# A change to a kernel

A Trainium2 kernel in raw Bass. Each change is traced through the code before it is run; then its result is given, and at the end why.

## The inputs

The reference program's inputs, by name, type and shape:

~~~text
x: float32 [4, 128, 64, 160]
L0_conv_w1: float32 [128, 128]
L0_conv_b1: float32 [128]
L0_conv_g1: float32 [128]
L0_conv_be1: float32 [128]
L0_conv_m1: float32 [128]
L0_conv_v1: float32 [128]
L0_conv_off_w: float32 [27, 256, 3, 3]
L0_conv_off_b: float32 [27]
L0_conv_dcn_w: float32 [128, 128, 3, 3]
L0_conv_dcn_b: float32 [128]
L0_conv_g2: float32 [128]
L0_conv_be2: float32 [128]
L0_conv_m2: float32 [128]
L0_conv_v2: float32 [128]
L1_conv_kernel_td: float32 [128, 1, 9, 128]
L1_conv_kernel_dt: float32 [128, 1, 9, 128]
L1_conv_kernel_lr: float32 [128, 1, 9, 128]
L1_conv_kernel_rl: float32 [128, 1, 9, 128]
~~~

## The kernel

This version passes the check below. Parts that the changes do not touch are left out, as marked.

~~~python
from contextlib import ExitStack
import numpy as np
import concourse.bass as bass
from concourse import mybir
F32 = mybir.dt.float32
F32R = mybir.dt.float32r
I32 = mybir.dt.int32
U32 = mybir.dt.uint32
ALU = mybir.AluOpType
ACT = mybir.ActivationFunctionType
B, C, H, W = 4, 128, 64, 160
WP = W + 2
P = 128
PIX = H * WP
TILES = PIX // P
GROUPS = TILES // 3
GW = 3 * P
TAPS = 9
TG = 24
FLIP = TG * 512
FEAT = (H + 2) * WP + 2
# ... lines 22 to 25 left out
CH = 27
BR = 4
BANDS = H // BR
SH, SW = H + 8, W + 8
XR = 8
FREE = 1
# ... lines 32 to 34 left out
def shape_constants():
    c = np.zeros((P, N_CONST), np.float32)
    at = 0
# ... lines 38 to 53 left out
def build(nc, x, consts, params, w1t, offw, offb, dcnw, sweepw, out):
# ... lines 55 to 63 left out
    with ExitStack() as ctx:
        def sb(name, shape, dt=F32):
            return ctx.enter_context(nc.sbuf_tensor(name, shape, dt))
        def sem(name):
            return ctx.enter_context(nc.semaphore(name))
# ... lines 69 to 75 left out
        at = 0
# ... lines 77 to 86 left out
        select = cst[0:96, at:at + 3 * CH].rearrange("p (a o) -> p a o", a=3)
        inv1, inv2, c1, c2 = (bn[:, k:k + 1] for k in (2, 3, 4, 5))
        stat = sb("stat", [P, 2 * BANDS, 6])
        mv = sb("mv", [P, 2])
        dev = sb("dev", [P, 4])
        norm = sb("norm", [P, 2, 2])
        SHARED = 5920
        arena = sb("arena", [P, FLIP + FEAT + SHARED])
        def carve(start):
            at = [start]
            def part(n):
                a = arena[:, at[0]:at[0] + n]
                at[0] += n
                assert at[0] <= FLIP + FEAT + SHARED
                return a
            return part
        part = carve(0)
        flip = part(FLIP)
        feat = part(FEAT)
        raw = part(4 * BR * WP).rearrange("p (s r w) -> p s r w", s=4, w=WP)
        fband = part(2 * BR * W).rearrange("p (s r w) -> p s r w", s=2, w=W)
        stage = part(2 * 512).rearrange("p (s n) -> p s n", s=2)
        tband = part(2 * 512).rearrange("p (s t c) -> p s t c", s=2, c=C)
        part = carve(FLIP + FEAT)
        ysb = part(GW + 2)
        off = part(CH * 27).rearrange("p (t o) -> p t o", o=27)
        pyx = part(CH * 18)
        fl_f = part(CH * 18)
        gt = part(CH * 18)
        mask = part(CH * 9)
        wa = part(CH * 9)
        wb = part(CH * 9)
        wout = part(CH * 36)
        ridx = part(CH * 9)
# ... lines 121 to 135 stand in the diff
        res = sb("res", [P, 3, 2, P])
        pre = sb("pre", [P, 3, P])
        mid = sb("mid", [P, 3, P])
        samp = sb("samp", [P, 3, 3, P])
        def bank(name, shape):
            return ctx.enter_context(nc.psum_tensor(name, shape, F32))
        pt = [bank(f"pt{u}", [P, 512]) for u in range(3)]
# ... lines 143 to 149 stand in the diff
        raw_in = [sem(f"raw_in{s}") for s in range(4)]
        raw_used = sem("raw_used")
        raw_saved = [sem(f"raw_saved{s}") for s in range(4)]
        stat_step = sem("stat_step")
        avg_mm = sem("avg_mm")
        std_done = sem("std_done")
        norm_ready = sem("norm_ready")
        flip_zero = sem("flip_zero")
        edges_zero = sem("edges_zero")
# ... lines 159 to 184 left out
        blended = sem("blended")
        pt_mm = sem("pt_mm")
        samp_ready = sem("samp_ready")
        acc_mm = sem("acc_mm")
        pre_ready = sem("pre_ready")
        pre_sum = sem("pre_sum")
        mid_ready = sem("mid_ready")
        mid_saved = [sem(f"mid_saved{s}") for s in range(3)]
        wstage_in = sem("wstage_in")
        wstage_split = sem("wstage_split")
# ... lines 195 to 208 stand in the diff
        V_STEPS, H_STEPS = H - 1, W - 1
        NXR = H // XR
        LAST = B * GROUPS
        def before(g, j):
            return (g, j - 1) if j else (g - 1, 2)
        def program(e, loop):
            def group(g, items=(), first=False, hooks=((), (), ())):
                for j in range(3):
                    if j < len(items):
                        items[j]()
                    if j == 2 and len(items) == 4:
                        items[3]()
                    e.tile(g, j, first and j == 0, first, hooks[j])
            def prepare_alone(b):
                e.begin(b)
                with loop(0, 2) as i:
# ... lines 225 to 227 left out
                with loop(0, 4) as i:
# ... lines 229 to 231 left out
                with loop(0, TG // 2) as i:
                    e.table_rows(b, i)
                e.offsets_begin(b)
                for c in range(3):
                    with loop(0, 9) as i:
# ... lines 237 to 239 left out
            def prepare_between(b, g0):
                e.begin(b)
                for i in range(2):
                    group(g0 + i, [lambda q=q: e.statistics(b, i, q) for q in range(4)], first=(g0 + i == 0))
                e.image_norm(b)
                with loop(0, 4) as i:
                    group(i + (g0 + 2), [lambda q=q: e.band(b, i, q) for q in range(2)])
                e.save_feat(b)
                with loop(0, 3) as i:
                    group(i + (g0 + 6), [lambda q=q: e.table_rows(b, 4 * i + q) for q in range(4)])
                e.offsets_begin(b)
                for c in range(3):
                    if (g0 + 9 + 3 * c) % GROUPS == 0:
                        e.gate((g0 + 9 + 3 * c) // GROUPS)
                    with loop(0, 3) as i:
                        group(i + (g0 + 9 + 3 * c), [lambda q=q: e.offsets(b, c, 3 * i + q) for q in range(3)])
                    if c:
# ... lines 257 to 268 stand in the diff
            for b in range(1, B):
                prepare_between(b, 18 * (b - 1))
                e.save_weights(b, 2)
            e.gate(2)
            e.gate(3)
            group(54)
            e.sweep_load(0)
            group(55)
            e.sweep_begin(0)
# ... lines 278 to 299 stand in the diff
            e.sweep_load(1)
# ... lines 301 to 317 stand in the diff
            return [9 * i // n for i in range(n)]
        class Idle:
            def nothing(self, *a):
                pass
            start = end = begin = statistics = image_norm = band = save_feat = table_rows = offsets = offsets_begin = nothing
            weights = save_weights = gate = tile = last_tile = sweep_load = sweep_begin = sweep_weights = nothing
            row_step = turn_corner = col_step = sweep_end = nothing
        def row_count(p, sweep, t):
            return t + (2 * p + sweep) * V_STEPS
        def col_count(p, sweep, t):
            return t + (2 * p + sweep - 2) * H_STEPS
        def row_at(sweep, t):
            return bass.ds(t + 5, 1) if sweep == 0 else bass.ds(t * -1 + (4 + H - 2), 1)
        def col_at(sweep, t):
            return bass.ds(t + 5, 1) if sweep == 2 else bass.ds(t * -1 + (4 + W - 2), 1)
        block = ctx.enter_context(nc.Block())
        @block.sync
        def _(sp):
            class Loads(Idle):
                def start(self):
                    for count in (feat_done, tband_ready, y_ready, off_done, sel_mm):
                        sp.sem_inc(count, FREE)
                    for count in (*raw_saved, *tband_saved, *out_saved, *mid_saved):
                        sp.sem_inc(count, 16 * FREE)
                    sp.dma_start(cst[:], consts).then_inc(const_in, 16)
                    sp.dma_start(prm[:], params).then_inc(const_in, 16)
                    sp.dma_start(w1_sb[:], w1t).then_inc(const_in, 16)
                    sp.dma_start(offw_sb[:], offw).then_inc(const_in, 16)
                    sp.dma_start(offb_sb[:], offb.partition_broadcast(P)).then_inc(const_in, 16)
                    sp.dma_start(dcn_sb[:], dcnw).then_inc(const_in, 16)
                    sp.wait_ge(zeroed, 1)
                    for corner, back in enumerate(BACKS):
                        for lo, hi in ((0, FRONT - back), (NTR - back, NTR)):
                            for r in range(lo, hi, P):
                                n = min(P, hi - r)
                                for rows, row0 in table_of:
                                    sp.dma_start(rows[row0 + r:row0 + r + n, corner * C:(corner + 1) * C],
                                                 tband[0:n, 0, 0]).then_inc(edge_saved, 16)
                def gate(self, b):
                    sp.wait_ge(wout_saved, 48 * (b + 1))
                    sp.wait_ge(iout_saved, 48 * (b + 1))
                    sp.wait_ge(feat_saved, 16 * (b + 1))
                    for s in range(4):
                        sp.wait_ge(raw_saved[s], 64 * (b + 1) + 16 * FREE)
                def store_mid(self, g, j):
                    sp.wait_ge(mid_ready, 3 * g + (j + 1))
                    sp.dma_start(mid_pos[:, bass.ds(g * GW + j * P, P)], mid[:, j, :]).then_inc(mid_saved[j], 16)
                def tile(self, g, j, first, first_group, hooks):
                    if not first_group:
                        sp.wait_ge(blended, 81 * g + 27 * (j - 2))
                    sp.dma_start(wts[:, j], wts_d[:, bass.ds(g * 108 + j * 36, 36)].rearrange("p (k c) -> p k c", c=4)).then_inc(wts_in[j], 16)
                    if not first_group:
                        sp.wait_ge(fetched[j], 144 * g)
                    sp.dma_start(idx[:, j], idx_d[:, bass.ds(g * 27 + j * 9, 9)]).then_inc(idx_in[j], 16)
                    if not first_group:
                        self.store_mid(g - 1, j)
                    sp.dma_start(res[:, j, 0, :], feat_pos[:, bass.ds(g * GW + j * P, P)]).then_inc(res_in[j], 16)
                    sp.dma_start(res[:, j, 1, :], x_pos[:, bass.ds(g * GW + j * P, P)]).then_inc(res_in[j], 16)
                def last_tile(self):
# ... lines 377 to 387 stand in the diff
                                sp.wait_ge(out_saved[s], 16 * i + 16 * ((NXR // 2) * (2 * p + im) + FREE))
                                sp.dma_start(xres[:, s], mid_img[:, 2 * p + im, bass.ds((2 * i + s) * XR, XR), 0:W]).then_inc(xres_in[s], 16)
                def end(self):
                    for s in range(2):
                        sp.wait_ge(out_saved[s], 16 * ((NXR // 2) * B + FREE))
            program(Loads(), sp.Fori)
        @block.gpsimd
        def _(pool):
            class Gathers(Idle):
                def start(self):
                    pool.memset(flip, 0.0).then_inc(flip_zero, 1)
                def gate(self, b):
# ... lines 400 to 402 left out
                    for s in range(2):
                        pool.wait_ge(tband_saved[s], 64 * (TG // 2) * (b + 1) + 16 * FREE)
                def tile(self, g, j, first, first_group, hooks):
                    pool.wait_ge(idx_in[j], 16 * g + 16)
                    if not first_group:
                        pool.wait_ge(pt_mm, 9 * g + (3 * j - 6))
                    pool.sem_inc(fetch_begun, 1)
                    for k in range(TAPS):
# ... lines 411 to 415 left out
        def _(pe):
# ... lines 417 to 421 left out
            def turn(g, j, u, first):
# ... lines 423 to 425 left out
                for k in range(3):
                    mm = pe.transpose(pt[u][:, k * P:(k + 1) * P], corners[:, j, 3 * u + k, 0:C], ident)
                mm.then_inc(pt_mm, 1)
            def product(g, j, u):
# ... lines 430 to 432 left out
                for k in range(3):
                    mm = pe.matmul(pacc[:, 0:P], dcn_sb[:, 3 * u + k, :], samp[:, u, k, :],
                                   start=(u == 0 and k == 0), stop=(u == 2 and k == 2))
                mm.then_inc(acc_mm, 1)
            class Products(Idle):
                def start(self):
                    pe.wait_ge(const_in, 96)
                def image_norm(self, b):
                    pe.wait_ge(off_done, GROUPS * b + FREE)
# ... lines 442 to 444 left out
                def band(self, b, i, q):
                    for s in range(2):
                        n = 4 * i + (BANDS * b + 2 * q + s)
                        pe.wait_ge(f_ready, n + 1)
                        pe.wait_ge(feat_done, n + FREE)
                        for h, ps in enumerate((pa, pb)):
                            mm = pe.matmul(ps[:, 0:2 * W], w1_sb[:], fband[:, s, 2 * h:2 * h + 2, :], start=True, stop=True)
                        mm.then_inc(feat_mm, 1)
                def save_feat(self, b):
                    pe.wait_ge(feat_done, BANDS * (b + 1) + FREE)
                def table_rows(self, b, m):
                    for s, ps in enumerate((pa, pb)):
                        pe.wait_ge(staged, 2 * m + (TG * b + s + 1))
                        pe.wait_ge(tband_ready, 2 * m + (TG * b + s + FREE - 1) if b else 2 * m + (s + FREE))
                        for t in range(4):
                            mm = pe.transpose(ps[:, t * P:(t + 1) * P], stage[:, s, t * P:(t + 1) * P], ident)
                        mm.then_inc(turned, 1)
                def offsets_begin(self, b):
                    pe.wait_ge(tband_ready, TG * (b + 1) + FREE)
                def offsets(self, b, c, i):
                    n = i + (GROUPS * b + 9 * c)
                    pe.wait_ge(y_ready, n + FREE)
                    for k in range(6):
                        src = (flip, feat)[k // 3]
                        mm = pe.matmul(pa[0:96, 0:GW + 2], offw_sb[:, k, :], src[:, bass.ds(i * GW + (9 * c * GW + (k % 3) * WP), GW + 2)],
                                       start=(k == 0), stop=(k == 5))
                    mm.then_inc(conv_mm, 1)
                    pe.wait_ge(y_ready, n + (1 + FREE))
                    pe.wait_ge(off_done, n + FREE)
                    for t in range(3):
                        for kx in range(3):
                            mm = pe.matmul(pb[:, t * CH:(t + 1) * CH], ysb[0:96, t * P + kx:t * P + kx + P], select[:, kx, :],
                                           start=(kx == 0), stop=(kx == 2))
                    mm.then_inc(sel_mm, 1)
                def tile(self, g, j, first, first_group, hooks):
                    lag = [] if first else [
                        (-0.5, lambda: turn(*before(g, j), 2, first_group and j == 1)),
                        (0.5, lambda: product(*before(g, j), 1)),
                        (1.5, lambda: product(*before(g, j), 2))]
# ... lines 484 to 490 stand in the diff
                def last_tile(self):
                    turn(LAST - 1, 2, 2, False)
                    product(LAST - 1, 2, 1)
                    product(LAST - 1, 2, 2)
                def sweep_begin(self, p):
                    pe.wait_ge(off_done, GROUPS * B + FREE)
# ... lines 497 to 524 stand in the diff
        def _(act):
            def root(n):
                act.wait_ge(stat_step, 5 * n + 4)
                act.activation(dev[:, 3:4], dev[:, 2:3], ACT.Sqrt).then_inc(std_done, 1)
            def scale_corner(g, j, u):
                if u == 0:
                    act.wait_ge(wts_in[j], 16 * g + 16)
                    act.wait_ge(fetched[j], 144 * g + 144)
                for k in range(3 * u, 3 * u + 3):
                    op = act.activation(corners[:, j, k, 0:C], corners[:, j, k, 0:C], ACT.Copy, scale=wts[:, j, k, 0:1])
                op.then_inc(scaled, 1)
            def keep_samples(g, j, u, first):
                act.wait_ge(pt_mm, 9 * g + (3 * j + u + 1))
                if not first:
                    act.wait_ge(acc_mm, 9 * g + (3 * j + u - 2))
                act.copy(samp[:, u].rearrange("p k n -> p (k n)"), pt[u][:, 0:3 * P]).then_inc(samp_ready, 1)
            def normalize(g, j, first_group):
                act.wait_ge(acc_mm, 9 * g + (3 * j + 3))
                if not first_group:
                    act.wait_ge(mid_ready, 3 * g + (j - 2))
                act.activation(pre[:, j], pacc[:, 0:P], ACT.Identity, bias=c2, scale=inv2).then_inc(pre_ready, 1)
            class Activations(Idle):
# ... lines 547 to 555 left out
                def load(self, b, at, q, second):
                    if second:
                        for s in range(2):
                            act.wait_ge(raw_saved[2 * q + s], 16 * at + 16 * (4 * b + FREE))
                    else:
                        act.wait_ge(raw_used, 4 * at + (16 * b + 2 * q + 1))
                    for s in range(2):
                        rows = bass.ds(at * 16 + (8 * q + 4 * s), BR)
                        act.dma_start(raw[:, 2 * q + s, :, 0:W], x[b, :, rows, :]).then_inc(raw_in[2 * q + s], 16)
# ... lines 565 to 601 left out
                def save_feat(self, b):
                    act.wait_ge(feat_done, BANDS * (b + 1) + FREE)
                    act.dma_start(feat_pos[:, b * PIX:(b + 1) * PIX], feat[:, WP + 1:WP + 1 + PIX]).then_inc(feat_saved, 16)
                    for s in range(2):
                        act.wait_ge(tband_saved[s], 64 * (TG // 2) * b + 16 * FREE)
                def table_rows(self, b, m):
                    for s, ps in enumerate((pa, pb)):
                        act.wait_ge(turned, 2 * m + (TG * b + s + 3))
                        act.wait_ge(tband_saved[s], 64 * m + (64 * (TG // 2) * b + 16 * FREE))
                        act.copy(tband[:, s].rearrange("p t c -> p (t c)"), ps[:, 0:512]).then_inc(tband_ready, 1)
                    for s in range(2):
                        act.wait_ge(tband_ready, 2 * m + (TG * b + s + 1 + FREE))
                        for corner, back in enumerate(BACKS):
                            table, row0 = table_of[b]
                            rows = table[bass.ds(m * 1024 + (row0 + FRONT - back + 512 * s), 512), corner * C:(corner + 1) * C]
                            act.dma_start(rows.rearrange("(t p) c -> p t c", p=P), tband[:, s]).then_inc(tband_saved[s], 16)
                def offsets(self, b, c, i):
                    n = i + (GROUPS * b + 9 * c)
                    act.wait_ge(conv_mm, n + 1)
                    act.wait_ge(sel_mm, n + FREE)
                    act.copy(ysb[0:96, :], pa[0:96, 0:GW + 2]).then_inc(y_ready, 1)
                def offsets_begin(self, b):
                    for s in range(2):
                        act.wait_ge(tband_saved[s], 64 * (TG // 2) * (b + 1) + 16 * FREE)
                    for s in range(4):
                        act.wait_ge(raw_saved[s], 64 * (b + 1) + 16 * FREE)
                def weights(self, b, c):
                    act.wait_ge(off_done, GROUPS * b + 9 * (c + 1) + FREE)
                    act.wait_ge(calc, 14 * (3 * b + c))
                    act.activation(mask.rearrange("p (t k) -> p t k", k=9), off[:, :, 18:27], ACT.Sigmoid).then_inc(mask_ready, 1)
                def save_weights(self, b, c):
                    act.wait_ge(wout_ready, 2 * (3 * b + c + 1))
                    t0 = b * TILES + c * CH
# ... lines 635 to 649 stand in the diff
                def sweep_load(self, p):
                    act.wait_ge(pads_zero, 1)
                    if p:
                        act.wait_ge(out_ready, 2 * NXR)
                    for j in range(3):
                        act.wait_ge(mid_saved[j], 16 * (2 * GROUPS * (p + 1) + FREE))
                    for im in range(2):
                        act.dma_start(state[:, im, 4:4 + H, 4:4 + W], mid_img[:, 2 * p + im, :, 0:W]).then_inc(state_in[im], 16)
                def sweep_begin(self, p):
                    for im in range(2):
                        root(B + 2 * p + im)
                        act.wait_ge(norm_ready, B + 2 * p + im + 1)
# ... lines 662 to 667 stand in the diff
                            for s in range(2):
                                act.wait_ge(out_ready, 2 * i + (NXR * (2 * p + im) + s + 1))
                                act.dma_start(out[2 * p + im, :, bass.ds((2 * i + s) * XR, XR), :], xres[:, s]).then_inc(out_saved[s], 16)
            program(Activations(), act.Fori)
        @block.vector
        def _(dve):
            def group_norm(n, im):
# ... lines 675 to 678 left out
                dve.tensor_tensor(dev[:, 0:1], mv[:, 0:1], pa[:, 0:1], ALU.subtract).then_inc(stat_step, 1)
                dve.wait_ge(stat_step, s0 + 2)
                dve.scalar_tensor_tensor(out=dev[:, 1:2], in0=dev[:, 0:1], scalar=dev[:, 0:1], in1=mv[:, 1:2],
                                         op0=ALU.mult, op1=ALU.add).then_inc(stat_step, 1)
                dve.wait_ge(avg_mm, 2 * n + 2)
                dve.tensor_scalar(dev[:, 2:3], pa[:, 1:2], EPS, None, ALU.add).then_inc(stat_step, 1)
# ... lines 685 to 687 left out
                dve.scalar_tensor_tensor(out=norm[:, im, 1:2], in0=pa[:, 0:1], scalar=-1.0, in1=norm[:, im, 0:1],
                                         op0=ALU.mult, op1=ALU.mult).then_inc(norm_ready, 1)
            def rows_and_weights(b, c):
# ... lines 691 to 697 left out
                link(dve.tensor_tensor(pyx.rearrange("p (t k v) -> p t k v", t=CH, v=2),
                                       off[:, :, 0:18].rearrange("p t (k v) -> p t k v", v=2),
                                       yx_of[:, c * CH:(c + 1) * CH, :].unsqueeze(2).to_broadcast([P, CH, TAPS, 2]), ALU.add))
# ... lines 701 to 714 left out
                dve.tensor_scalar(iout[:], ridx, float(table_of[b][1] + FRONT + WP + 1), None, ALU.add).then_inc(wout_ready, 1)
# ... lines 716 to 723 left out
                dve.tensor_tensor(wq[:, :, 0], wb, wq[:, :, 1], ALU.subtract).then_inc(wout_ready, 1)
                dve.wait_ge(wout_ready, 2 * (n + 1))
                dve.sem_inc(calc, 1)
            def finish_tile(g, j):
                dve.wait_ge(pre_ready, 3 * g + (j + 1))
                dve.wait_ge(res_in[j], 32 * g + 32)
                dve.tensor_tensor(pre[:, j], pre[:, j], res[:, j, 0], ALU.add).then_inc(pre_sum, 1)
                dve.wait_ge(pre_sum, 3 * g + (j + 1))
                dve.wait_ge(mid_saved[j], 16 * g + 16 * FREE)
                dve.scalar_tensor_tensor(out=mid[:, j], in0=pre[:, j], scalar=0.0, in1=res[:, j, 1],
                                         op0=ALU.max, op1=ALU.add).then_inc(mid_ready, 1)
            def blend(g, j, u, c):
                for k in range(3):
# ... lines 737 to 739 left out
                    dve.scalar_tensor_tensor(out=tap[:, 0:C], in0=tap[:, c * C:(c + 1) * C],
                                             scalar=wts[:, j, 3 * u + k, c:c + 1], in1=tap[:, 0:C],
                                             op0=ALU.mult, op1=ALU.add).then_inc(blended, 1)
            class Vectors(Idle):
                def start(self):
                    dve.memset(arena[:, FLIP + FEAT:FLIP + FEAT + SHARED], 0.0).then_inc(zeroed, 1)
                    dve.sem_inc(raw_used, 3)
                    dve.sem_inc(flipped, 2)
                    dve.sem_inc(turned, 2)
                    dve.wait_ge(const_in, 96)
                    pr = prm[:].rearrange("p (l v) -> p l v", v=5)
                    dve.tensor_scalar(bn[:, 0:2], pr[:, :, 4], EPS, None, ALU.add).then_inc(bn_step, 1)
                    dve.wait_ge(bn_step, 2)
                    dve.reciprocal(bn[:, 0:2], bn[:, 6:8]).then_inc(bn_step, 1)
                    dve.wait_ge(bn_step, 3)
                    dve.tensor_tensor(bn[:, 2:4], bn[:, 0:2], pr[:, :, 1], ALU.mult)
                    dve.tensor_tensor(bn[:, 6:8], pr[:, :, 0], pr[:, :, 3], ALU.subtract).then_inc(bn_step, 1)
                    dve.wait_ge(bn_step, 4)
                    for l in range(2):
                        op = dve.scalar_tensor_tensor(out=bn[:, 4 + l:5 + l], in0=bn[:, 6 + l:7 + l], scalar=bn[:, 2 + l:3 + l],
# ... lines 760 to 767 stand in the diff
                        for h in range(2):
                            op = dve.bn_stats(stat[:, bass.ds(16 * i + (4 * q + 2 * s + h), 1), :].rearrange("p a s -> p (a s)"),
                                              raw[:, 2 * (q % 2) + s, 2 * h:2 * h + 2, 0:W])
                        op.then_inc(raw_used, 1)
                def image_norm(self, b):
                    dve.wait_ge(raw_used, 16 * (b + 1) + 3)
# ... lines 774 to 778 left out
                def band(self, b, i, q):
                    for s in range(2):
                        dve.wait_ge(f_ready, 4 * i + (BANDS * b + 2 * q + s + 1))
                        rows = flip[:, bass.ds((i * 16 + (8 * q + 4 * s + 1)) * WP, BR * WP)].rearrange("p (r w) -> p r w", w=WP)
                        dve.tensor_copy(rows[:, :, 1:1 + W], fband[:, s, :, ::-1]).then_inc(flipped, 1)
# ... lines 784 to 789 left out
                def offsets(self, b, c, i):
                    dve.wait_ge(sel_mm, i + (GROUPS * b + 9 * c + 1 + FREE))
                    dve.tensor_tensor(off[:, bass.ds(3 * i, 3), :], pb[:, 0:3 * CH].rearrange("p (t o) -> p t o", t=3),
                                      offb_sb[:].unsqueeze(1).to_broadcast([P, 3, CH]), ALU.add).then_inc(off_done, 1)
                def offsets_begin(self, b):
                    for s in range(2):
                        dve.wait_ge(tband_saved[s], 64 * (TG // 2) * (b + 1) + 16 * FREE)
                    for s in range(4):
                        dve.wait_ge(raw_saved[s], 64 * (b + 1) + 16 * FREE)
                    dve.wait_ge(feat_mm, BANDS * (b + 1))
                    dve.wait_ge(turned, TG * (b + 1) + 2)
                def weights(self, b, c):
                    dve.wait_ge(off_done, GROUPS * b + 9 * (c + 1) + FREE)
                    rows_and_weights(b, c)
                def tile(self, g, j, first, first_group, hooks):
                    spots = hook_spots(len(hooks))
                    for phase in range(9):
                        u, c = phase // 3, phase % 3 + 1
                        for i, spot in enumerate(spots):
                            if spot == phase:
                                hooks[i]()
# ... lines 811 to 813 left out
                    if not first:
                        finish_tile(*before(g, j))
                def last_tile(self):
                    finish_tile(LAST - 1, 2)
                def sweep_load(self, p):
                    if p == 0:
# ... lines 820 to 826 stand in the diff
                            for cols in (slice(0, 4), slice(4 + W, SW)):
                                op = dve.memset(state[:, im, 4:4 + H, cols], 0.0)
                        op.then_inc(pads_zero, 1)
                def sweep_begin(self, p):
                    for im in range(2):
                        dve.wait_ge(state_in[im], 16 * (p + 1))
                        with dve.Fori(0, H // 2) as i:
                            dve.bn_stats(stat[:, bass.ds(i, 1), :].rearrange("p a s -> p (a s)"),
                                         state[:, im, bass.ds(2 * i + 4, 2), 4:4 + W]).then_inc(state_stats, 1)
                        dve.wait_ge(state_stats, (H // 2) * (2 * p + im + 1))
                        group_norm(B + 2 * p + im, im)
                    inner = state[:, 1, 4:4 + H, 4:4 + W]
                    dve.wait_ge(norm_ready, B + 2 * p + 2)
# ... lines 840 to 894 stand in the diff
                                dve.wait_ge(xres_in[s], 16 * i + 16 * ((NXR // 2) * (2 * p + im) + 1))
                                dve.tensor_tensor(xres[:, s], xres[:, s], state[:, im, bass.ds((2 * i + s) * XR + 4, XR), 4:4 + W],
                                                  ALU.add).then_inc(out_ready, 1)
            program(Vectors(), dve.Fori)
def kernel(x, L0_conv_w1, L0_conv_b1, L0_conv_g1, L0_conv_be1, L0_conv_m1, L0_conv_v1, L0_conv_off_w, L0_conv_off_b,
# ... lines 900 to 903 left out
    offw = np.zeros((C, 2, 3, 3, 32), np.float32)
    offw[..., :CH] = np.asarray(L0_conv_off_w).reshape(CH, 2, C, 3, 3).transpose(2, 1, 3, 4, 0)
    arrays = {
# ... lines 907 to 912 left out
        "offw": offw.reshape(C, 6, 96),
        "offb": np.asarray(L0_conv_off_b),
        "dcnw": np.asarray(L0_conv_dcn_w).reshape(C, C, TAPS).transpose(1, 2, 0),
        "sweepw": np.stack([np.asarray(a)[:, 0].transpose(2, 1, 0) for a in (
# ... lines 917 to 924 left out
    args.append(nc.dram_tensor("out_0", (B, C, H, W), F32, kind="ExternalOutput").ap())
# ... lines 926 to 928 left out
~~~

## The check

Each version is built for the chip and then run in the instruction-level simulator with its race detector on. The run must end, and the outputs must be finite and agree with the reference within bounds. A version can fail by a data race, a semaphore race, a deadlock, NaN or inf, wrong values, a read of memory that it has not written, or a refusal by the build. The simulator fills memory that was never written with NaN and refuses most reads of bytes that still belong to an earlier tile.

## Change 1, to the kernel above

~~~diff
--- before.py
+++ after.py
@@ -121,15 +121,16 @@
         part = carve(0)
         state = part(2 * SH * SW).rearrange("p (b h w) -> p b h w", b=2, w=SW)
         wstage = part(TAPS * C)
-        xres = part(2 * XR * W).rearrange("p (s r w) -> p s r w", s=2, w=W)
+        xres_flat = part(2 * XR * W)
+        xres = xres_flat.rearrange("p (s r w) -> p s r w", s=2, w=W)
         fl_i = sb("fl_i", [P, CH * 18], I32)
         iout = sb("iout", [P, CH * 9], U32)
+        wcol = (wstage, xres_flat[:, 0:TAPS * C])
         sw_hi = sb("sw_hi", [P, TAPS, C], F32R)
         sw_lo = sb("sw_lo", [P, TAPS, C], F32R)
         row_hi = sb("row_hi", [P, 2, SW], F32R)
         row_lo = sb("row_lo", [P, 2, SW], F32R)
-        col_hi = sb("col_hi", [P, 2, SH], F32R)
-        col_lo = sb("col_lo", [P, 2, SH], F32R)
+        col = sb("col", [P, 2, 2, SH])
         corners = sb("corners", [P, 3, TAPS, 4 * C])
         wts = sb("wts", [P, 3, TAPS, 4])
         idx = sb("idx", [P, 3, TAPS], U32)
@@ -143,7 +144,7 @@
         pacc = bank("pacc", [P, 512])
         pa = bank("pa", [P, 512])
         pb = bank("pb", [P, 512])
-        pl = [bank(f"pl{u}", [P, 512]) for u in range(2)]
+        pl = bank("pl", [P, 512])
         const_in = sem("const_in")
         zeroed = sem("zeroed")
         bn_step = sem("bn_step")
@@ -195,14 +196,13 @@
         pads_zero = sem("pads_zero")
         state_in = [sem(f"state_in{s}") for s in range(2)]
         state_norm = sem("state_norm")
-        tap_mm = [sem(f"tap_mm{s}") for s in range(2)]
-        row_hi_ready = [sem(f"row_hi_ready{s}") for s in range(2)]
-        row_lo_ready = [sem(f"row_lo_ready{s}") for s in range(2)]
-        row_new = [sem(f"row_new{s}") for s in range(2)]
+        row_mm = sem("row_mm")
+        row_new = sem("row_new")
+        row_hi_ready = sem("row_hi_ready")
+        row_lo_ready = sem("row_lo_ready")
         col_mm = sem("col_mm")
-        col_hi_ready = sem("col_hi_ready")
-        col_lo_ready = sem("col_lo_ready")
-        col_new = sem("col_new")
+        col_ready = sem("col_ready")
+        col_kept = sem("col_kept")
         xres_in = [sem(f"xres_in{s}") for s in range(2)]
         out_ready = sem("out_ready")
         out_saved = [sem(f"out_saved{s}") for s in range(2)]
@@ -257,12 +257,11 @@
                         e.save_weights(b, c - 1)
                     e.weights(b, c)
             def row_hooks(p, sweep, i):
-                sub = [lambda q=q: e.row_step(p, sweep, 9 * i + q // 2, q % 2) for q in range(18)]
-                return [sub[3 * t:3 * t + 3] for t in range(6)]
-            def col_hooks(p, sweep, i, par):
-                sub = [lambda q=q: e.col_step(p, sweep, 26 * i + q, (q + par) % 2) for q in range(26)]
-                cuts = (0, 4, 8, 13, 17, 21, 26)
-                return [sub[cuts[t]:cuts[t + 1]] for t in range(6)]
+                sub = [lambda q=q: e.row_step(p, sweep, 21 * i + q) for q in range(21)]
+                return [sub[21 * t // 12:21 * (t + 1) // 12] for t in range(12)]
+            def col_hooks(p, sweep, t0, n):
+                sub = [lambda q=q: e.col_step(p, sweep, t0 + q, (q + H_STEPS * sweep) % 2) for q in range(n)]
+                return [sub[n * t // 3:n * (t + 1) // 3] for t in range(3)]
             e.start()
             prepare_alone(0)
             e.gate(0)
@@ -278,22 +277,18 @@
             g0 = 56
             for sweep in range(2):
                 e.sweep_weights(0, sweep)
-                with loop(0, 7) as i:
+                with loop(0, 3) as i:
                     hooks = row_hooks(0, sweep, i)
-                    group(2 * i + g0, hooks=hooks[0:3])
-                    group(2 * i + (g0 + 1), hooks=hooks[3:6])
-                g0 += 14
+                    for k in range(4):
+                        group(4 * i + (g0 + k), hooks=hooks[3 * k:3 * k + 3])
+                g0 += 12
             e.turn_corner(0)
             for sweep in range(2, 4):
-                par = (H_STEPS * sweep) % 2
                 e.sweep_weights(0, sweep)
-                with loop(0, 6) as i:
-                    hooks = col_hooks(0, sweep, i, par)
-                    group(2 * i + g0, hooks=hooks[0:3])
-                    group(2 * i + (g0 + 1), hooks=hooks[3:6])
-                for t in range(156, H_STEPS):
-                    e.col_step(0, sweep, t, (t + par) % 2)
-                g0 += 12
+                with loop(0, 13) as i:
+                    group(i + g0, hooks=col_hooks(0, sweep, 12 * i, 12))
+                group(g0 + 13, hooks=col_hooks(0, sweep, 156, H_STEPS - 156))
+                g0 += 14
             assert g0 == LAST
             e.last_tile()
             e.sweep_end(0)
@@ -301,17 +296,16 @@
             e.sweep_begin(1)
             for sweep in range(2):
                 e.sweep_weights(1, sweep)
-                with loop(0, V_STEPS) as i:
-                    for im in range(2):
-                        e.row_step(1, sweep, i, im)
+                with loop(0, V_STEPS // 3) as i:
+                    for q in range(3):
+                        e.row_step(1, sweep, 3 * i + q)
             e.turn_corner(1)
             for sweep in range(2, 4):
-                par = (H_STEPS * sweep) % 2
                 e.sweep_weights(1, sweep)
                 with loop(0, H_STEPS // 2) as i:
                     for q in range(2):
-                        e.col_step(1, sweep, 2 * i + q, (q + par) % 2)
-                e.col_step(1, sweep, H_STEPS - 1, (H_STEPS - 1 + par) % 2)
+                        e.col_step(1, sweep, 2 * i + q, (q + H_STEPS * sweep) % 2)
+                e.col_step(1, sweep, H_STEPS - 1, (H_STEPS - 1 + H_STEPS * sweep) % 2)
             e.sweep_end(1)
             e.end()
         def hook_spots(n):
@@ -377,11 +371,19 @@
                     for j in range(3):
                         self.store_mid(LAST - 1, j)
                 def sweep_weights(self, p, sweep):
-                    w = 4 * p + sweep
                     sp.wait_ge(pads_zero, 1)
-                    sp.wait_ge(wstage_split, 2 * w)
-                    sp.dma_start(wstage, sweepw[:, sweep]).then_inc(wstage_in, 16)
+                    if sweep < 2:
+                        sp.wait_ge(wstage_split, 2 * (2 * p + sweep))
+                    if sweep == 0 and p:
+                        sp.wait_ge(col_mm, H_STEPS * 2 * p)
+                    if sweep == 2:
+                        sp.wait_ge(wstage_split, 2 * (2 * p + 2))
+                    if sweep == 3 and p:
+                        for s in range(2):
+                            sp.wait_ge(out_saved[s], 16 * (NXR * p + FREE))
+                    sp.dma_start(wcol[1] if sweep == 3 else wstage, sweepw[:, sweep]).then_inc(wstage_in, 16)
                 def sweep_end(self, p):
+                    sp.wait_ge(col_mm, 2 * H_STEPS * (p + 1))
                     for im in range(2):
                         with sp.Fori(0, NXR // 2) as i:
                             for s in range(2):
@@ -484,7 +486,7 @@
                     own = [(2.9, lambda: turn(g, j, 0, first)), (5.9, lambda: turn(g, j, 1, first)),
                            (6.5, lambda: product(g, j, 0))]
                     spots = hook_spots(len(hooks))
-                    ahead = [(spots[i] - 2.5 if len(hooks) == 3 else spots[i - 1] + 0.1 if i else -1.0,
+                    ahead = [(spots[i - 1] + 0.1 if i else -1.0,
                               lambda i=i: hooks[i]()) for i in range(len(hooks))]
                     for _, piece in sorted(lag + own + ahead, key=lambda at: at[0]):
                         piece()
@@ -497,28 +499,27 @@
                     for im in range(2):
                         group_average(B + 2 * p + im)
                 def sweep_weights(self, p, sweep):
-                    pe.wait_ge(wstage_split, 2 * (4 * p + sweep + 1))
-                def row_step(self, p, sweep, t, im):
+                    if sweep < 2:
+                        pe.wait_ge(wstage_split, 2 * (2 * p + sweep + 1))
+                    else:
+                        pe.wait_ge(wstage_in, 16 * (4 * p + sweep + 1))
+                def row_step(self, p, sweep, t):
                     n = row_count(p, sweep, t)
-                    pe.wait_ge(row_new[im], n + (p + 1))
+                    pe.wait_ge(row_hi_ready, n + (p + 1))
                     for part in range(3):
                         if part == 2:
-                            pe.wait_ge(row_lo_ready[im], n + (p + 1))
+                            pe.wait_ge(row_lo_ready, n + (p + 1))
                         for k in range(TAPS):
-                            mm = pe.matmul(pl[im][:, 0:W], (sw_lo if part == 1 else sw_hi)[:, k, :],
-                                           (row_lo if part == 2 else row_hi)[:, im, k:k + W],
+                            mm = pe.matmul(pl[:, 0:2 * W], (sw_lo if part == 1 else sw_hi)[:, k, :],
+                                           (row_lo if part == 2 else row_hi)[:, :, k:k + W],
                                            start=(part == 0 and k == 0), stop=(part == 2 and k == TAPS - 1))
-                    mm.then_inc(tap_mm[im], 1)
+                    mm.then_inc(row_mm, 1)
                 def col_step(self, p, sweep, t, par):
                     n = col_count(p, sweep, t)
-                    pe.wait_ge(col_hi_ready, n + (p + 1))
-                    for part in range(3):
-                        if part == 2:
-                            pe.wait_ge(col_lo_ready, n + (p + 1))
-                        for k in range(TAPS):
-                            mm = pe.matmul(pl[par][:, 0:2 * H], (sw_lo if part == 1 else sw_hi)[:, k, :],
-                                           (col_lo if part == 2 else col_hi)[:, :, k:k + H],
-                                           start=(part == 0 and k == 0), stop=(part == 2 and k == TAPS - 1))
+                    pe.wait_ge(col_ready, n + (p + 1))
+                    for k in range(TAPS):
+                        mm = pe.matmul(pl[:, 0:2 * H], wcol[sweep - 2].rearrange("p (k o) -> p k o", o=C)[:, k, :], col[:, par, :, k:k + H],
+                                       start=(k == 0), stop=(k == TAPS - 1))
                     mm.then_inc(col_mm, 1)
             program(Products(), pe.Fori)
         @block.scalar
@@ -635,15 +636,16 @@
                     act.dma_start(wts_d[:, t0 * 36:(t0 + CH) * 36], wout).then_inc(wout_saved, 16)
                     act.dma_start(idx_d[:, t0 * 9:(t0 + CH) * 9], iout[:]).then_inc(iout_saved, 16)
                 def tile(self, g, j, first, first_group, hooks):
-                    scale_corner(g, j, 0)
+                    pieces = [(-1, lambda: scale_corner(g, j, 0)), (0.3, lambda: scale_corner(g, j, 1)),
+                              (0.4, lambda: scale_corner(g, j, 2)), (3.5, lambda: keep_samples(g, j, 0, first)),
+                              (6.4, lambda: keep_samples(g, j, 1, first))]
                     if not first:
-                        keep_samples(*before(g, j), 2, first_group and j == 1)
-                    scale_corner(g, j, 1)
-                    scale_corner(g, j, 2)
-                    if not first:
-                        normalize(*before(g, j), first_group)
-                    keep_samples(g, j, 0, first)
-                    keep_samples(g, j, 1, first)
+                        pieces += [(-0.2, lambda: keep_samples(*before(g, j), 2, first_group and j == 1)),
+                                   (2.5, lambda: normalize(*before(g, j), first_group))]
+                    spots = hook_spots(len(hooks))
+                    pieces += [(spots[i] + 1.2, hooks[i]) for i in range(len(hooks))]
+                    for _, piece in sorted(pieces, key=lambda at: at[0]):
+                        piece()
                 def last_tile(self):
                     keep_samples(LAST - 1, 2, 2, False)
                     normalize(LAST - 1, 2, False)
@@ -662,6 +664,11 @@
                         if im == 0:
                             inner = state[:, im, 4:4 + H, 4:4 + W]
                             act.activation(inner, inner, ACT.Identity, bias=norm[:, im, 1:2], scale=norm[:, im, 0:1]).then_inc(state_norm, 1)
+                def col_step(self, p, sweep, t, par):
+                    n = col_count(p, sweep, t)
+                    act.wait_ge(col_ready, n + (p + 2))
+                    act.copy(state[:, :, 4:4 + H, col_at(sweep, t)].rearrange("p b h w -> p b (h w)"),
+                             col[:, 1 - par, :, 4:4 + H]).then_inc(col_kept, 1)
                 def sweep_end(self, p):
                     for im in range(2):
                         with act.Fori(0, NXR // 2) as i:
@@ -760,8 +767,9 @@
                                                       in1=pr[:, l, 2:3], op0=ALU.mult, op1=ALU.add)
                     op.then_inc(bn_step, 1)
                     dve.memset(feat, 0.0).then_inc(flip_zero, 1)
-                    for edge in (row_hi, row_lo, col_hi, col_lo):
-                        dve.memset(edge[:].bitcast(F32), 0.0).then_inc(edges_zero, 1)
+                    for edge in (row_hi[:].bitcast(F32), row_lo[:].bitcast(F32), col[:]):
+                        dve.memset(edge, 0.0).then_inc(edges_zero, 1)
+                    dve.sem_inc(col_kept, 2)
                 def statistics(self, b, i, q):
                     for s in range(2):
                         dve.wait_ge(raw_in[2 * (q % 2) + s], 32 * i + 16 * (8 * b + q // 2 + 1))
@@ -820,7 +828,7 @@
                         dve.wait_ge(conv_mm, GROUPS * B)
                         dve.wait_ge(feat_saved, 16 * B)
                         dve.wait_ge(wout_saved, 48 * B)
-                        dve.wait_ge(edges_zero, 4)
+                        dve.wait_ge(edges_zero, 3)
                         for im in range(2):
                             for rows in (slice(0, 4), slice(4 + H, SH)):
                                 dve.memset(state[:, im, rows, :], 0.0)
@@ -840,55 +848,47 @@
                     dve.tensor_scalar(inner, inner, norm[:, 1, 0:1], norm[:, 1, 1:2], ALU.mult, ALU.add).then_inc(state_norm, 1)
                     dve.wait_ge(state_norm, 2 * p + 2)
                     if p:
-                        for im in range(2):
-                            dve.wait_ge(tap_mm[im], 2 * V_STEPS * p)
-                    for im in range(2):
-                        row = state[:, im, 4, 4:4 + W]
-                        dve.tensor_copy(row_hi[:, im, 4:4 + W], row).then_inc(row_new[im], 1)
-                        dve.wait_ge(row_new[im], (2 * V_STEPS + 1) * p + 1)
-                        dve.tensor_tensor(row_lo[:, im, 4:4 + W], row, row_hi[:, im, 4:4 + W].bitcast(F32), ALU.subtract).then_inc(row_lo_ready[im], 1)
+                        dve.wait_ge(row_mm, 2 * V_STEPS * p)
+                    self.split_row(state[:, :, 4, 4:4 + W], 2 * V_STEPS * p, p)
+                def split_row(self, row, n, p):
+                    dve.tensor_scalar(row_hi[:, :, 4:4 + W], row, 1.0, None, ALU.mult).then_inc(row_hi_ready, 1)
+                    dve.wait_ge(row_hi_ready, n + (p + 1))
+                    dve.tensor_tensor(row_lo[:, :, 4:4 + W], row, row_hi[:, :, 4:4 + W].bitcast(F32),
+                                      ALU.subtract).then_inc(row_lo_ready, 1)
                 def sweep_weights(self, p, sweep):
-                    w = 4 * p + sweep
-                    if sweep in (1, 2):
-                        for im in range(2):
-                            dve.wait_ge(tap_mm[im], V_STEPS * (2 * p + sweep))
-                    elif w:
-                        dve.wait_ge(col_mm, H_STEPS * (2 * p + (1 if sweep == 3 else 0)))
-                    dve.wait_ge(wstage_in, 16 * (w + 1))
+                    if sweep > 1:
+                        return
+                    w = 2 * p + sweep
+                    if w:
+                        dve.wait_ge(row_mm, V_STEPS * w)
+                    dve.wait_ge(wstage_in, 16 * (4 * p + sweep + 1))
                     taps = wstage.rearrange("p (k o) -> p k o", o=C)
                     dve.tensor_copy(sw_hi[:], taps).then_inc(wstage_split, 1)
                     dve.wait_ge(wstage_split, 2 * w + 1)
                     dve.tensor_tensor(sw_lo[:], taps, sw_hi[:].bitcast(F32), ALU.subtract).then_inc(wstage_split, 1)
-                def row_step(self, p, sweep, t, im):
+                def row_step(self, p, sweep, t):
                     n = row_count(p, sweep, t)
-                    row = state[:, im, row_at(sweep, t), 4:4 + W]
-                    taps = pl[im][:, 0:W].unsqueeze(1)
-                    dve.wait_ge(tap_mm[im], n + 1)
-                    dve.scalar_tensor_tensor(out=row_hi[:, im:im + 1, 4:4 + W], in0=taps, scalar=0.0, in1=row, op0=ALU.max, op1=ALU.add)
-                    dve.scalar_tensor_tensor(out=row, in0=taps, scalar=0.0, in1=row, op0=ALU.max, op1=ALU.add).then_inc(row_new[im], 1)
-                    dve.wait_ge(row_new[im], n + (p + 2))
-                    dve.tensor_tensor(row_lo[:, im:im + 1, 4:4 + W], row, row_hi[:, im:im + 1, 4:4 + W].bitcast(F32),
-                                      ALU.subtract).then_inc(row_lo_ready[im], 1)
+                    row = state[:, :, row_at(sweep, t), 4:4 + W].rearrange("p b h w -> p b (h w)")
+                    dve.wait_ge(row_mm, n + 1)
+                    dve.scalar_tensor_tensor(out=row, in0=pl[:, 0:2 * W].rearrange("p (b w) -> p b w", b=2), scalar=0.0,
+                                             in1=row, op0=ALU.max, op1=ALU.add).then_inc(row_new, 1)
+                    dve.wait_ge(row_new, n + 1)
+                    self.split_row(row, n + 1, p)
                 def turn_corner(self, p):
-                    for im in range(2):
-                        dve.wait_ge(row_new[im], (2 * V_STEPS + 1) * (p + 1))
+                    dve.wait_ge(row_new, 2 * V_STEPS * (p + 1))
                     if p:
                         dve.wait_ge(col_mm, 2 * H_STEPS * p)
-                    col = state[:, :, 4:4 + H, 4]
-                    dve.tensor_copy(col_hi[:, :, 4:4 + H], col).then_inc(col_hi_ready, 1)
-                    dve.wait_ge(col_hi_ready, (2 * H_STEPS + 1) * p + 1)
-                    dve.tensor_tensor(col_lo[:, :, 4:4 + H], col, col_hi[:, :, 4:4 + H].bitcast(F32), ALU.subtract).then_inc(col_lo_ready, 1)
+                        dve.wait_ge(col_kept, 2 * H_STEPS * p + 2)
+                    dve.tensor_copy(col[:, 0, :, 4:4 + H], state[:, :, 4:4 + H, 4]).then_inc(col_ready, 1)
                 def col_step(self, p, sweep, t, par):
                     n = col_count(p, sweep, t)
-                    col = state[:, :, 4:4 + H, col_at(sweep, t)].rearrange("p b h w -> p b (h w)")
-                    taps = pl[par][:, 0:2 * H].rearrange("p (b h) -> p b h", b=2)
+                    old = state[:, :, 4:4 + H, col_at(sweep, t)].rearrange("p b h w -> p b (h w)")
                     dve.wait_ge(col_mm, n + 1)
-                    dve.scalar_tensor_tensor(out=col_hi[:, :, 4:4 + H], in0=taps, scalar=0.0, in1=col, op0=ALU.max, op1=ALU.add).then_inc(col_hi_ready, 1)
-                    dve.scalar_tensor_tensor(out=col, in0=taps, scalar=0.0, in1=col, op0=ALU.max, op1=ALU.add).then_inc(col_new, 1)
-                    dve.wait_ge(col_new, n + 1)
-                    dve.tensor_tensor(col_lo[:, :, 4:4 + H], col, col_hi[:, :, 4:4 + H].bitcast(F32), ALU.subtract).then_inc(col_lo_ready, 1)
+                    dve.wait_ge(col_kept, n + 1)
+                    dve.scalar_tensor_tensor(out=col[:, 1 - par, :, 4:4 + H], in0=pl[:, 0:2 * H].rearrange("p (b h) -> p b h", b=2),
+                                             scalar=0.0, in1=old, op0=ALU.max, op1=ALU.add).then_inc(col_ready, 1)
                 def sweep_end(self, p):
-                    dve.wait_ge(col_new, 2 * H_STEPS * (p + 1))
+                    dve.wait_ge(col_kept, 2 * H_STEPS * (p + 1) + 2)
                     for im in range(2):
                         with dve.Fori(0, NXR // 2) as i:
                             for s in range(2):
~~~

### Trace

1. Hunks in diff order.
 - Carve: names `xres_flat`; `wcol` = (`wstage`, `xres_flat[:, 0:1152]`); `col_hi`/`col_lo` become fp32 `col` [P,2,2,72].
 - PSUM: two `pl` banks become one.
 - Semaphores: `row_mm`, `row_new`, `row_hi_ready`, `row_lo_ready` each cover both images; `col_ready` and `col_kept` are new.
 - Hooks and `program`: 12+12+14+14 groups in pass 0; rows in threes in pass 1.
 - SP `sweep_weights`: new waits, and sweep 3 lands in `wcol[1]`; `sweep_end` gains a `col_mm` wait.
 - PE: hook spots, joint row matmul, one-part fp32 column matmul.
 - ACT: `tile` reordered; `col_step` copies `col` into `state`.
 - DVE: `edges_zero` 3, `col_kept` +2, `split_row`, `sweep_weights` for sweeps 0 and 1 only, new steps.

2. Space and operands. `state` is 2·72·168 = 24192 elements, `wstage` 1152, `xres_flat` 2560, ending at 27904 of 12288+10694+5920 = 28902. `col` holds what the two old tensors held. The banks are pt×3, pacc, pa, pb, pl: seven of eight. A row matmul writes 320 fp32 and a column matmul 128, both inside one 2 KiB bank. Column operands are fp32 on both sides, and the new DVE instructions have at most one PSUM input. Nothing illegal shows.

3. Trip counts. Rows: 3 trips × 21 = 63 = `V_STEPS`; pass 1 does 21 × 3. Columns: 13 × 12 = 156, plus 3 = 159. Groups: 56+52 = 108 = `LAST`. All agree.

4. Row chain. `split_row(..., 2 * V_STEPS * p, p)` brings `row_hi_ready` to 1 at p=0. PE step n waits for n+p+1, and the DVE waits `row_mm` n+1 before touching `pl`, `row` or `row_hi`. For t=0 the values are 1, then 1; for sweep 1, t=62, n=125 they are 126, then 126. The next write of `pl` waits for `row_hi_ready`, raised after `row_new` shows the PSUM read finished. `row_lo` is rewritten only after the matmul that read it. At p=1, `row_mm` 126 guards the first split. Ordered.

5. Column buffers. Is `col[1 - par]` overwritten while ACT still copies it? Step n writes the buffer that step n-2 wrote; the DVE waits `col_kept >= n + 1`, and with 2 preset that means copies 0 to n-2 are done. PE read that buffer at step n-1, covered by `col_mm` n+1. At the corner, sweep 3 t=0 (n=159) reads column 162, which step 157 produced; `col_kept` 160 covers exactly copies up to 157. Parity: the last of sweep 2 has par 0 and writes buffer 1; sweep 3 t=0 has par (0+477)%2 = 1. `turn_corner` at p=1 waits 318 matmuls and 320 kept. The buffers hold.

6. Deadlock in pass 0. With four hooks the spots are 0, 2, 4, 6. PE runs h0 at -1, h1 at 0.1, h2 at 2.1, h3 at 4.1; each needs the DVE's previous hook, already due by that phase. ACT copies at 1.2, 3.2, 5.2, 7.2. DVE h3 needs ACT h1 at 3.2, behind `normalize` at 2.5, which needs PE's product at 1.5, which needs only DVE h0. DVE h1 of the next tile needs ACT 7.2, behind `keep_samples` 1, behind PE's turn at 5.9, which needs blends of phases 3 to 5. No cycle.

7. `xres_flat` as weights. Before sweep 3 at p=0 the old scratch there (`wout` and others) is finished: SP waits `pads_zero`, and the DVE raises that after `wout_saved`, 48·B. `sweep_end` waits `col_mm` 318·(p+1), so the residual load cannot overtake PE's reads. At p=1, `out_saved` ≥ 16·9 shows the 8 stores per slot of pass 0 are done. Those bytes are free when written.

8. `wstage_in` is one semaphore for all eight loads. Can two loads be in flight together? Pass 0: sweep 1 waits `wstage_split` 2, sweep 2 waits 4. Sweep 3 has no direct wait on sweep 2's landing, but SP first goes through the tiles of groups 80 to 93. `tile` waits `blended, 81 * g + 27 * (j - 2)`; blends of group 80 onward follow the DVE's column hooks, which wait `col_mm`, which follows PE's wait for `wstage_in` 48. So the sweep 3 load is issued only after 48 was truly reached. Pass 0 is closed.

9. The same pair in pass 1. SP's `row_step`, `turn_corner` and `col_step` are `nothing`, so only `sweep_weights` bodies remain. Values:
 - sweep 0: `wstage_split` 4 and `col_mm` 318, count goes to 80;
 - sweep 1: `wstage_split` 6, to 96;
 - sweep 2: `wstage_split` 8, load into `wstage`, to 112;
 - sweep 3: `out_saved` ≥ 144, load into `xres_flat`, to 128.
 Does `out_saved` 144 order the last load behind the one before it? Those stores come from `sweep_end(0)`; they depend on nothing in pass 1's sweep 2. They may be complete long before SP passes the sweep 2 load, so nothing holds SP back: both loads are issued one after the other.

10. The reader is PE's `pe.wait_ge(wstage_in, 16 * (4 * p + sweep + 1))`, which for p=1, sweep 2 is 112. With the count at 96 and two loads adding 16 each, 112 can be reached by, say, 9 increments of the first and 7 of the second. The Trainium skill's page on DMA says the engines of a transfer finish independently, and that two DMAs in flight sharing a semaphore let such a wait pass before the earlier has fully landed. Sharing SP's queue does not keep the second load's increments behind all of the first's. PE could arrive late, after all of sweep 1's rows, yet slow arrival is not an ordering; no semaphore separates the two loads. The removed line `sp.wait_ge(wstage_split, 2 * w)` had provided that separation, since the DVE's split implied landing.

11. Is there a second guard on sweep 2's read of `wstage`? PE's `col_step` waits `col_ready`, raised by `turn_corner` from `row_new`; no DVE line waits for `wstage_in` in sweeps 2 and 3, because `if sweep > 1: return`. So 112 is the sole guard, and it is ambiguous. A resulting read of half-landed weights would be the consequence.

12. Weighing. Shapes, banks, row counts, column buffers and pass 0 loads hold. The fault is in pass 1: the wait for 112 can be met by increments of the sweep 3 load, on every schedule that the printed semaphores allow SP to take. Wrong weights would need unlucky timing, while the ambiguous wait is structural. The forecast is a semaphore race on `wstage_in`.

Verdict before the run: it fails with a semaphore race (chance of passing: 8 in 100).

### Result

The version failed with a semaphore race.

~~~text
SemaphoreRace: PE (I-15310) waits for semaphore $163 wstage_in >= 112, which can be met by SP (I-2873) (incremented it to 112) and also by SP (I-2884) (incremented it to 128): on hardware the wait may pass after either.
~~~

## Trying a fix

Steps 9 to 11 found it: PE's wait for `wstage_in` 112 is the one for pass 1, sweep 2; I-2873 is that sweep's load, I-2884 sweep 3's. SP must see 112 before issuing the latter. Pass 0 has step 8's chain.

~~~diff
--- before.py
+++ after.py
@@ -380,4 +380,5 @@
                         sp.wait_ge(wstage_split, 2 * (2 * p + 2))
                     if sweep == 3 and p:
+                        sp.wait_ge(wstage_in, 16 * (4 * p + 3))
                         for s in range(2):
                             sp.wait_ge(out_saved[s], 16 * (NXR * p + FREE))
~~~

With p=1 the new wait is for 112, so SP issues the load to 128 only after all increments to 112. PE's own wait then has one meaning, whichever engine passes first. SP waits only for loads already issued, and sweep 1's and sweep 2's loads depend on no later SP step, so no deadlock follows. The remaining risk is a data race or wrong column values that the first message hid; buffers and counts recount well. Chance of passing: 86 in 100.

The patched version passed the check.

The run confirms that the one added wait clears the reported race and that nothing behind it fails the check; the patched version was not run on a chip. The patch cures the fault and gives up the overlap of pass 1's last two weight loads. "SP must see 112" is too strong: a wait for `col_mm` at 319, PE's first column step of pass 1, would also order the load.

## Why change 1 failed

The deciding rule is in the Trainium skill's page on DMA: with two DMAs in flight on one semaphore, a wait can pass before the earlier has landed. A later increment is safe after the wait, or after the increments that it counted; here it was neither. Before the change, each load followed the previous weights' split. A chip may thus read half-landed weights, though unlikely in time; not run.

The trace in hindsight. The trace's forecast was right, by the right cause, and steps 9 and 10 decided it. Recounted and sound: 144 = 16·(8 + 1), groups 80 to 93, `col_kept` 160, and 24192 + 1152 + 2560 = 27904.

Step 12 is too wide in "on every schedule that the printed semaphores allow": the sweep 3 load may be issued after the sweep 2 load has landed, and then that run meets the wait by the right load alone. The race needs only that some schedule permits the overlap.

The patched version settles, in the simulator, the doubts closed in steps 4 to 7, whose lines it keeps. Steps 6 and 8 lean on left-out lines: the waits that open PE's `turn` and `product`, and the lines in DVE's `tile` that follow the hooks. What they say of those lines cannot be checked in the print.

To carry over. When a change drops or replaces a wait that stood between loads that share one completion semaphore, check for each later load, in each pass, which remaining wait proves that the previous load has landed; a wait on unrelated stores does not.
